# A change to a kernel

A Trainium2 kernel in Tile for eight cores. Each change is traced through the code before it is run; then its result is given, and at the end why.

## The inputs

From the reference program:

~~~python
kernel_name = 'mk_decoder_postln_d1_seqx_r8_0d24fe'
~~~

The reference program's inputs, by name, type and shape, before any split over the cores:

~~~text
x: bfloat16 [16, 100, 128]
ctx_1024: bfloat16 [16, 1444, 128]
L0_attn_Wh: bfloat16 [128, 128]
L0_attn_bh: bfloat16 [128]
L0_attn_Wq: bfloat16 [128, 128]
L0_attn_bq: bfloat16 [128]
L0_attn_Wk: bfloat16 [128, 128]
L0_attn_bk: bfloat16 [128]
L0_attn_Wv: bfloat16 [128, 128]
L0_attn_bv: bfloat16 [128]
L0_attn_beta: bfloat16 [128]
L0_attn_ln_w: bfloat16 [128]
L0_attn_ln_b: bfloat16 [128]
L0_attn_Wo: bfloat16 [128, 128]
L0_attn_bo: bfloat16 [128]
L0_xattn_qln_g: bfloat16 [128]
L0_xattn_qln_b: bfloat16 [128]
L0_xattn_kvln_g: bfloat16 [128]
L0_xattn_kvln_b: bfloat16 [128]
L0_xattn_Wq: bfloat16 [128, 128]
L0_xattn_Wk: bfloat16 [128, 128]
L0_xattn_Wv: bfloat16 [128, 128]
L0_xattn_Wg: bfloat16 [128, 128]
L0_xattn_bg: bfloat16 [128]
L0_xattn_Wo: bfloat16 [128, 128]
L0_ffn_Wr: bfloat16 [128, 8]
L0_ffn_Wg: bfloat16 [8, 128, 512]
L0_ffn_Wu: bfloat16 [8, 128, 512]
L0_ffn_Wd: bfloat16 [8, 512, 128]
~~~

## The kernel

This version passes the check below.

~~~python
import math
import numpy as np
import ml_dtypes
import concourse.tile as tile
from concourse import bass, mybir
N_CORES = 8
NB = 2
NQ = 100
C = 128
NH = 16
KEYS = 1444
NT = 11
REM = KEYS - NT * 128
NE = 8
HID = 512
EPS = 1e-5
HALF = 8 * NQ
DEPTH_SCALE = 1.0 / math.sqrt(12)
F32 = mybir.dt.float32
BF16 = mybir.dt.bfloat16
ALU = mybir.AluOpType
ACT = mybir.ActivationFunctionType
C_ID = 0
C_M144 = 128
C_HM = C_M144 + 144
C_END = C_HM + 4
def _consts():
    a = np.zeros((128, C_END), np.float32)
    a[:, C_ID:C_ID + 128] = np.eye(128)
    j = np.arange(128)
    a[:, C_M144:C_M144 + 128] = (j[:, None] % NH) == (j[None, :] % NH)
    a[:, C_M144 + 128:C_M144 + 144] = (j[:, None] % NH) == np.arange(NH)[None, :]
    for i in range(4):
        a[:, C_HM + i] = ((j % 32) // 8) == i
    return a.astype(ml_dtypes.bfloat16)
def input_shard_spec():
    ax = ("core_a", "core_b", "hbm")
    return {"x": (ax, None, None), "ctx_1024": (ax, None, None)}
def kernel(tc, ins, outs):
    nc = tc.nc
    x, ctx, out = ins["x"], ins["ctx_1024"], outs[0]
    V, S, G, T = nc.vector, nc.scalar, nc.gpsimd, nc.tensor
    consts_d = nc.inline_tensor(_consts())
    from contextlib import ExitStack
    with ExitStack() as es:
        cp = es.enter_context(tc.sbuf_pool(name="cp", bufs=1))
        wk = es.enter_context(tc.sbuf_pool(name="wk", bufs=2))
        pp = es.enter_context(tc.sbuf_pool(name="pp", bufs=4))
        ps = es.enter_context(tc.psum_pool(name="ps", bufs=2))
        def row(name):
            return ins[name][:].unsqueeze(0)
        def col(name):
            return ins[name][:].unsqueeze(1)
        xs = cp.tile([NQ, NB, C], BF16, name="xs")
        nc.sync.dma_start(out=xs[:], in_=x[:, :, :].rearrange("b n c -> n b c"))
        cst = cp.tile([128, C_END], BF16, name="cst")
        S.dma_start(out=cst[:], in_=consts_d[:])
        ident = cst[:, C_ID:C_ID + 128]
        m144 = cst[:, C_M144:C_M144 + 144]
        hmask = cst[:, C_HM:C_HM + 4]
        brow = cp.tile([1, 7, 128], BF16, name="brow")
        BK, BQ, BV, BH, BETA, BO, BG = range(7)
        for i, nm in ((BK, "attn_bk"), (BV, "attn_bv"), (BQ, "attn_bq"), (BH, "attn_bh"), (BETA, "attn_beta")):
            G.dma_start(out=brow[:, i, :], in_=row("L0_" + nm))
        wkvh = cp.tile([128, 3, 128], BF16, name="wkvh")
        wq = cp.tile([128, 128], BF16, name="wq")
        xw = cp.tile([128, 5, 128], BF16, name="xw")
        XQ, XK, XV, XG, XO = range(5)
        cx = cp.tile([128, 23, C], BF16, name="cx")
        wo = cp.tile([128, 128], BF16, name="wo")
        lnw_b = cp.tile([NQ, 128], BF16, name="lnw_b")
        lnb_b = cp.tile([NQ, 128], BF16, name="lnb_b")
        lncol = cp.tile([128, 4], BF16, name="lncol")
        def load_ctx(b, t0, n, eng):
            s0 = 12 * b + t0
            eng.dma_start(out=cx[:, s0:s0 + n, :],
                          in_=ctx[b, 128 * t0:128 * (t0 + n), :].rearrange("(p t) d -> p t d", t=n))
        V.memset(cx[:, 11, :], 0.0)
        nc.sync.dma_start(out=wkvh[:, 0, :], in_=ins["L0_attn_Wk"][:, :])
        nc.sync.dma_start(out=wkvh[:, 1, :], in_=ins["L0_attn_Wv"][:, :])
        nc.sync.dma_start(out=wq[:], in_=ins["L0_attn_Wq"][:, :])
        load_ctx(0, 0, 4, nc.sync)
        nc.sync.dma_start(out=wkvh[:, 2, :], in_=ins["L0_attn_Wh"][:, :])
        nc.sync.dma_start(out=lnw_b[:], in_=ins["L0_attn_ln_w"][:].partition_broadcast(NQ))
        nc.sync.dma_start(out=lnb_b[:], in_=ins["L0_attn_ln_b"][:].partition_broadcast(NQ))
        nc.sync.dma_start(out=xw[:, XK, :], in_=ins["L0_xattn_Wk"][:, :])
        nc.sync.dma_start(out=wo[:], in_=ins["L0_attn_Wo"][:, :])
        nc.sync.dma_start(out=xw[:, XQ, :], in_=ins["L0_xattn_Wq"][:, :])
        nc.sync.dma_start(out=xw[:, XV, :], in_=ins["L0_xattn_Wv"][:, :])
        G.dma_start(out=brow[:, BO, :], in_=row("L0_attn_bo"))
        for i, nm in enumerate(["kvln_g", "kvln_b", "qln_g", "qln_b"]):
            G.dma_start(out=lncol[:, i:i + 1], in_=col("L0_xattn_" + nm))
        G.dma_start(out=brow[:, BG, :], in_=row("L0_xattn_bg"))
        load_ctx(0, 4, 7, nc.sync)
        nc.sync.dma_start(out=xw[:, XG, :], in_=ins["L0_xattn_Wg"][:, :])
        nc.sync.dma_start(out=xw[:, XO, :], in_=ins["L0_xattn_Wo"][:, :])
        nc.sync.dma_start(out=cx[0:REM, 11, :], in_=ctx[0, 128 * NT:KEYS, :])
        nc.sync.dma_start(out=cx[64:64 + REM, 11, :], in_=ctx[1, 128 * NT:KEYS, :])
        load_ctx(1, 0, 11, nc.sync)
        wr = cp.tile([128, NE], BF16, name="wr")
        nc.sync.dma_start(out=wr[:], in_=ins["L0_ffn_Wr"][:, :])
        wg = cp.tile([128, NE, HID], BF16, name="wg")
        wu = cp.tile([128, NE, HID], BF16, name="wu")
        wd = cp.tile([128, NE, HID], BF16, name="wd")
        for h in range(2):
            e = slice(4 * h, 4 * h + 4)
            nc.sync.dma_start(out=wg[:, e, :], in_=ins["L0_ffn_Wg"][e].rearrange("e c h -> c e h"))
            nc.sync.dma_start(out=wu[:, e, :], in_=ins["L0_ffn_Wu"][e].rearrange("e c h -> c e h"))
            nc.sync.dma_start(out=wd[:, e, :].rearrange("p e (t c) -> p e t c", t=4),
                              in_=ins["L0_ffn_Wd"][e].rearrange("e (p t) c -> p e t c", t=4))
        ones = cp.tile([1, 2 * NQ], BF16, name="ones")
        V.memset(ones[:], 1.0)
        vo = cp.tile([NQ, NB, 144], BF16, name="vo")
        V.memset(vo[:, :, 128:144], 1.0)
        tw = cp.tile([1, 4], F32, name="tw")
        S.activation(tw[:, 0:1], ones[:, 0:1], ACT.Sigmoid)
        vext = cp.tile([128, 24, NH, 9], BF16, name="vext")
        V.memset(vext[:, 0:11, :, 8], 1.0)
        V.memset(vext[:, 12:23, :, 8], 1.0)
        for s_, k0 in ((11, 0), (23, 64)):
            G.memset(vext[:, s_, :, :], 0.0)
            G.memset(vext[k0:k0 + REM, s_, :, 8], 1.0)
        xhT = cp.tile([128, 23, 128], BF16, name="xhT")
        neghalf = cp.tile([128, 4], F32, name="neghalf")
        V.memset(neghalf[:], -0.5)
        epsc = cp.tile([128, 2], F32, name="epsc")
        V.memset(epsc[:, 0:1], EPS)
        V.memset(epsc[:, 1:2], EPS * EPS / (1.0 + EPS))
        Pb = [cp.tile([128, HALF + 28], BF16, name="P%d" % i) for i in range(4)]
        for i in range(4):
            G.memset(Pb[i][:, HALF:HALF + 28], 0.0)
        def psm(nm="mm", shape=(128, 512), dt=F32):
            return ps.tile(list(shape), dt, name=nm, tag="mm", bufs=2)
        def psp(nm="pp", shape=(128, 512), dt=F32):
            return ps.tile(list(shape), dt, name=nm, tag="pp", bufs=1)
        def pss():
            return ps.tile([128, 2, 512], F32, name="ss", tag="ss")
        def bn(src, nm):
            st = wk.tile([NQ, 6], F32, name="st" + nm)
            mv = wk.tile([NQ, 2], F32, name="mv" + nm)
            V.bn_stats(st[:], src)
            V.bn_aggr(mv[:], st[:])
            return mv
        def rsqrt(dst, var, eps):
            p, n = var.shape[0], var.shape[1]
            ve = wk.tile([128, 4], F32, name="ve")
            G.tensor_scalar_add(ve[0:p, 0:n], var, eps)
            G.tensor_tensor(out=dst, in0=ve[0:p, 0:n], in1=neghalf[0:p, 0:n], op=ALU.pow)
        xT = cp.tile([128, NB, NQ], BF16, name="xT")
        ks = cp.tile([NQ, NB, 128], BF16, name="ks")
        qT = cp.tile([128, NB, NQ], BF16, name="qT")
        hw = cp.tile([NQ, NB, 128], F32, name="hw")
        hb = cp.tile([NQ, NB, 128], F32, name="hb")
        hmf = cp.tile([128, 4], F32, name="hmf")
        wkm = cp.tile([128, 4, 128], BF16, name="wkm")
        A = cp.tile([128, 4, 512], BF16, name="A")
        wT = cp.tile([128, 3, 128], BF16, name="wT")
        lnf = cp.tile([128, 4], F32, name="lnf")
        Us = [[cp.tile([128, 400], BF16, name="U%d%d" % (b, g)) for g in range(4)] for b in range(NB)]
        x1s = [cp.tile([NQ, 128], F32, name="x1_%d" % b) for b in range(NB)]
        gates = [cp.tile([NQ, 128], F32, name="gate%d" % b) for b in range(NB)]
        x2s = [cp.tile([NQ, 128], F32, name="x2_%d" % b) for b in range(NB)]
        x2bs = [cp.tile([NQ, 128], BF16, name="x2b_%d" % b) for b in range(NB)]
        x2Ts = [cp.tile([128, NQ], BF16, name="x2T_%d" % b) for b in range(NB)]
        xcs = [cp.tile([128, NE, NQ], BF16, name="xc_%d" % b) for b in range(NB)]
        D = {}
        def phase_a(b):
            xb = xs[:, b, :]
            p2 = psm()
            T.matmul(p2[:, 0:144], lhsT=ks[:, b, :], rhs=vo[:, b, :], start=True, stop=True)
            M = wk.tile([128, 144], BF16, name="M")
            V.tensor_mul(M[:], p2[:, 0:144], m144)
            yield "kv"
            p3 = psm()
            T.matmul(p3[0:NQ, 0:144], lhsT=qT[:, b, :], rhs=M[:], start=True, stop=True)
            yield "num"
            r = wk.tile([NQ, 16], F32, name="rden")
            V.reciprocal(r[:], p3[0:NQ, 128:144])
            at = wk.tile([NQ, 128], F32, name="at")
            V.tensor_mul(at[:].rearrange("p (m h) -> p m h", h=NH),
                         p3[0:NQ, 0:128].rearrange("p (m h) -> p m h", h=NH),
                         r[:].unsqueeze(1).to_broadcast([NQ, 8, NH]))
            mv = bn(at[:], "a")
            rs = wk.tile([NQ, 1], F32, name="rsa")
            rsqrt(rs[:], mv[:, 1:2], EPS)
            yield "stat"
            if b:
                yield
            V.scalar_tensor_tensor(at[:], in0=at[:], scalar=mv[:, 0:1], in1=hw[:, b, :],
                                   op0=ALU.subtract, op1=ALU.mult)
            yield "stt"
            gt = wk.tile([NQ, 128], BF16, name="gt")
            V.scalar_tensor_tensor(gt[:], in0=at[:], scalar=rs[:], in1=hb[:, b, :], op0=ALU.mult, op1=ALU.add)
            yield "gt"
            p4 = psm()
            T.matmul(p4[0:NQ, 0:128], lhsT=ones[:, 0:NQ], rhs=brow[:, BO, :], start=True, stop=False)
            pg = psm("gTp", (128, NQ), BF16)
            T.transpose(pg[:], gt[:], ident[0:NQ, 0:NQ])
            yield "T"
            gT = wk.tile([128, NQ], BF16, name="gT")
            V.tensor_copy(gT[:], pg[:])
            yield "gT"
            T.matmul(p4[0:NQ, 0:128], lhsT=gT[:], rhs=wo[:], start=False, stop=True)
            yield "wo"
            y = wk.tile([NQ, 128], F32, name="ya")
            V.scalar_tensor_tensor(y[:], in0=p4[0:NQ, 0:128], scalar=0.0, in1=xb, op0=ALU.max, op1=ALU.add)
            yield from phase_a2(b, y)
        def phase_a2(b, y):
            mv = bn(y[:], "b")
            r2 = wk.tile([NQ, 2], F32, name="r2")
            rsqrt(r2[:, 0:1], mv[:, 1:2], EPS * EPS / (1.0 + EPS))
            rsqrt(r2[:, 1:2], mv[:, 1:2], EPS)
            yield "stat2"
            if b:
                yield
            z = wk.tile([NQ, 128], BF16, name="z")
            V.tensor_scalar(z[:], y[:], mv[:, 0:1], r2[:, 0:1], op0=ALU.subtract, op1=ALU.mult)
            yield "z"
            pz = psm("zTp", (128, NQ), BF16)
            T.transpose(pz[:], z[:], ident[0:NQ, 0:NQ])
            yield "zT"
            qn = wk.tile([128, NQ], BF16, name="qn")
            V.tensor_scalar(qn[:], pz[:], lnf[:, 2:3], lnf[:, 3:4], op0=ALU.mult, op1=ALU.add)
            D["a", b] = (y, mv, r2, qn)
            yield "qn"
        def make_u(b):
            qn = D["a", b][3]
            ups = []
            for g in range(4):
                up = psm()[:] if g < 2 or b else pss()[:, 0, :] if g == 2 else psp()[:]
                for i in range(4):
                    T.matmul(up[:, NQ * i:NQ * i + NQ], lhsT=A[:, g, 128 * i:128 * i + 128], rhs=qn[:],
                             start=True, stop=True)
                if b == 0 and g % 2 == 0:
                    S.copy(out=Us[b][g][:], in_=up[:, 0:400])
                else:
                    V.tensor_copy(Us[b][g][:], up[:, 0:400])
                yield
        def phase_b(b):
            y, mv, r2, qn = D["a", b]
            V.tensor_scalar(x1s[b][:], y[:], mv[:, 0:1], r2[:, 1:2], op0=ALU.subtract, op1=ALU.mult)
            p6 = psm()
            T.matmul(p6[0:NQ, 0:128], lhsT=ones[:, 0:NQ], rhs=brow[:, BG, :], start=True, stop=False)
            T.matmul(p6[0:NQ, 0:128], lhsT=qn[:], rhs=wT[:, 1, :], start=False, stop=True)
            yield
            yield
            S.activation(gates[b][:], p6[0:NQ, 0:128], ACT.Tanh, scale=0.5)
            G.tensor_scalar(gates[b][:], gates[b][:], 1.0, 0.5, op0=ALU.add, op1=ALU.mult)
            yield
        groups = {0: (0, 2), 6: (2, 2), 1: (4, 4), 2: (8, 4), 3: (12, 4), 4: (16, 4), 5: (20, 3)}
        def pbn(gi, t):
            t0, n = groups[gi]
            if t == 0:
                D["p", gi] = (wk.tile([128, 4, 6], F32, name="cst6"), wk.tile([128, 4, 2], F32, name="cmv", bufs=3),
                              wk.tile([128, 4], F32, name="crs", bufs=3))
            if t < n:
                V.bn_stats(D["p", gi][0][:, t, :], cx[:, t0 + t, :])
        def paggr(gi):
            t0, n = groups[gi]
            st, mv, rs = D["p", gi]
            for t in range(n):
                V.bn_aggr(mv[:, t, :], st[:, t, :])
            rsqrt(rs[:, 0:n], mv[:, 0:n, 1], EPS)
        def pnorm(gi, ts, eng):
            t0, n = groups[gi]
            st, mv, rs = D["p", gi]
            if ("xh", gi) not in D:
                D["xh", gi] = wk.tile([128, 4, 128], BF16, name="xh")
            xh = D["xh", gi]
            for t in ts:
                if t < n:
                    eng.tensor_scalar(xh[:, t, :], cx[:, t0 + t, :], mv[:, t, 0:1], rs[:, t:t + 1],
                                      op0=ALU.subtract, op1=ALU.mult)
        def ptrans(gi):
            t0, n = groups[gi]
            pt = psp("xhTp", (128, 4, 128), BF16)
            for t in range(n):
                T.transpose(pt[:, t, :], D["xh", gi][:, t, :], ident)
                if t == n - 1:
                    V.tensor_scalar(xhT[:, t0:t0 + n, :], pt[:, 0:n, :], lnf[:, 0:1], lnf[:, 1:2],
                                    op0=ALU.mult, op1=ALU.add)
                    if gi == 2:
                        V.memset(xhT[:, 11, REM:64], 0.0)
                        V.memset(xhT[:, 11, 64 + REM:128], 0.0)
                yield
        def vproj(gi):
            t0, n = groups[gi]
            pv = psp()
            for t in range(n):
                T.matmul(pv[:, 128 * t:128 * t + 128], lhsT=xhT[:, t0 + t, :], rhs=wT[:, 0, :], start=True, stop=True)
                if t < n - 1:
                    yield
            m = 3 if gi == 2 else n
            V.tensor_copy(vext[:, t0:t0 + m, :, 0:8],
                          pv[:, 0:128 * m].rearrange("p (t h e) -> p t h e", h=NH, e=8))
            if gi == 2:
                for s_, k0 in ((11, 0), (23, 64)):
                    V.tensor_copy(vext[k0:k0 + REM, s_, :, 0:8],
                                  pv[k0:k0 + REM, 384:512].rearrange("p (h e) -> p h e", e=8))
            yield
        SC = 1.0 / math.sqrt(8.0)
        def score(k, slot, half, parts):
            P = Pb[k % 4]
            sp = pss()
            for g2 in range(2):
                for (b, k0, kn) in parts:
                    T.matmul(sp[k0:k0 + kn, g2, 0:400], lhsT=xhT[:, slot, k0:k0 + kn],
                             rhs=Us[b][2 * half + g2][:], start=True, stop=True, tile_position=(0, k0))
            S.activation(P[:, 0:HALF].rearrange("p (g c) -> p g c", g=2), sp[:, :, 0:400], ACT.Exp, scale=SC)
        def apply(k, slot, half, parts):
            P = Pb[k % 4]
            for (b, k0, kn) in parts:
                vs = 23 if k0 else slot
                for h in range(8):
                    hh = 8 * half + h
                    T.matmul(acc[:, b, 9 * hh:9 * hh + 9], lhsT=P[:, NQ * h:NQ * h + 128],
                             rhs=vext[:, vs, hh, :], start=(k == 0 and h == 0),
                             stop=(slot == (11 if b == 0 else 22)), skip_group_check=True)
        def layernorm(y, dsts):
            mv = bn(y, "c")
            rs = wk.tile([NQ, 1], F32, name="rsc")
            rsqrt(rs[:], mv[:, 1:2], EPS)
            yield 2
            for d in dsts:
                V.tensor_scalar(d, y, mv[:, 0:1], rs[:], op0=ALU.subtract, op1=ALU.mult)
        def post_attn(b):
            ac = wk.tile([NQ, 144], F32, name="ac")
            V.tensor_copy(ac[:], acc[0:NQ, b, :])
            t9 = ac[:].rearrange("q (h e) -> q h e", e=9)
            r = wk.tile([NQ, NH], F32, name="rx")
            V.reciprocal(r[:], t9[:, :, 8])
            yg = wk.tile([NQ, NH, 8], F32, name="yg")
            V.tensor_mul(yg[:], t9[:, :, 0:8], r[:].unsqueeze(2).to_broadcast([NQ, NH, 8]))
            yb = wk.tile([NQ, 128], BF16, name="yb")
            V.tensor_mul(yb[:], yg[:].rearrange("q h e -> q (h e)"), gates[b][:])
            yield 1
            py = psm("yTp", (128, NQ), BF16)
            T.transpose(py[:], yb[:], ident[0:NQ, 0:NQ])
            yield 0
            yT = wk.tile([128, NQ], BF16, name="yT")
            V.tensor_copy(yT[:], py[:])
            yield 1
            po = psm()
            T.matmul(po[0:NQ, 0:128], lhsT=yT[:], rhs=wT[:, 2, :], start=True, stop=True)
            yield 0
            y = wk.tile([NQ, 128], F32, name="yx")
            V.tensor_add(y[:], po[0:NQ, 0:128], x1s[b][:])
            yield from layernorm(y[:], [x2bs[b][:], x2s[b][:]])
            yield 1
        def route(b):
            px = psm("x2Tp", (128, NQ), BF16)
            T.transpose(px[:], x2bs[b][:], ident[0:NQ, 0:NQ])
            yield 0
            V.tensor_copy(x2Ts[b][:], px[:])
            yield 1
            pr = psm()
            T.matmul(pr[0:NQ, 0:NE], lhsT=x2Ts[b][:], rhs=wr[:], start=True, stop=True)
            yield 0
            mx = wk.tile([NQ, 8], F32, name="mx")
            V.max(mx[:], pr[0:NQ, 0:NE])
            nm = wk.tile([NQ, 1], F32, name="nmx")
            V.tensor_scalar(nm[:], mx[:, 0:1], mx[:, 1:2], -0.5, op0=ALU.add, op1=ALU.mult)
            mk = wk.tile([NQ, NE], F32, name="mk")
            V.tensor_scalar(mk[:], pr[0:NQ, 0:NE], mx[:, 1:2], 0.5 * DEPTH_SCALE, op0=ALU.is_ge, op1=ALU.mult)
            yield 1
            th = wk.tile([NQ, NE], F32, name="th")
            S.activation(th[:], pr[0:NQ, 0:NE], ACT.Tanh, bias=nm[:])
            yield 1
            cw = wk.tile([NQ, NE], BF16, name="cw")
            V.scalar_tensor_tensor(cw[:], in0=th[:], scalar=1.0, in1=mk[:], op0=ALU.add, op1=ALU.mult)
            dg = wk.tile([NQ, NE, NQ], BF16, name="dg")
            for k in range(2):
                V.tensor_mul(dg[:, 4 * k:4 * k + 4, :], ident[0:NQ, 0:NQ].unsqueeze(1).to_broadcast([NQ, 4, NQ]),
                             cw[:, 4 * k:4 * k + 4].unsqueeze(2).to_broadcast([NQ, 4, NQ]))
                yield 1
                pc = psm()
                T.matmul(pc[:, 0:400], lhsT=x2bs[b][:], rhs=dg[:, 4 * k:4 * k + 4, :].rearrange("q e n -> q (e n)"),
                         start=True, stop=True)
                yield 0
                dst = xcs[b][:, 4 * k:4 * k + 4, :].rearrange("c e n -> c (e n)")
                if b == 1:
                    S.copy(out=dst, in_=pc[:, 0:400])
                else:
                    V.tensor_copy(dst, pc[:, 0:400])
                yield 1
        def lagged(g):
            for lag in g:
                for _ in range((lag or 0) + 1):
                    yield
        mine = [cp.tile([NQ, C], BF16, name="mine%d" % b) for b in range(NB)]
        class Ffn:
            def __init__(self, b, po):
                self.b, self.po, self.ps, self.h = b, po, {}, {}
            def g(self, e, slot=None):
                if slot is None:
                    t = pss()
                    slot = (t[:, 0, :], t[:, 1, :])
                self.ps[e] = slot
                for t in range(4):
                    T.matmul(slot[0][:, NQ * t:NQ * t + NQ], lhsT=wg[:, e, t::4], rhs=x2Ts[self.b][:],
                             start=True, stop=True)
            def u(self, e):
                for t in range(4):
                    T.matmul(self.ps[e][1][:, NQ * t:NQ * t + NQ], lhsT=wu[:, e, t::4], rhs=xcs[self.b][:, e, :],
                             start=True, stop=True)
            def gu(self, e, slot=None):
                self.g(e, slot)
                self.u(e)
            def silu(self, e):
                self.s = wk.tile([128, 400], BF16, name="sg", bufs=4)
                S.activation(self.s[:], self.ps[e][0][:, 0:400], ACT.Silu)
                self.h[e] = self.s
            def mul(self, e):
                hh = wk.tile([128, 400], BF16, name="hh", bufs=4)
                V.tensor_mul(hh[:], self.h[e][:], self.ps[e][1][:, 0:400])
                self.h[e] = hh
            def mul_pool(self, e):
                ub = wk.tile([128, 400], BF16, name="ub", bufs=3)
                S.copy(out=ub[:], in_=self.ps[e][1][:, 0:400])
                hh = wk.tile([128, 400], BF16, name="hh", bufs=4)
                G.tensor_mul(hh[:], self.h[e][:], ub[:])
                self.h[e] = hh
            def down(self, e):
                for t in range(4):
                    T.matmul(self.po[0:NQ, 0:128], lhsT=self.h[e][:, NQ * t:NQ * t + NQ],
                             rhs=wd[:, e, 128 * t:128 * t + 128],
                             start=(e == 0 and t == 0), stop=(e == NE - 1 and t == 3))
            def finish(self):
                y = wk.tile([NQ, 128], F32, name="yf")
                V.tensor_add(y[:], self.po[0:NQ, 0:128], x2s[self.b][:])
                yield from layernorm(y[:], [mine[self.b][:]])
        def weights_a():
            for i in range(4):
                S.mul(wkm[:, i, :], xw[:, XK, :], hmf[:, i:i + 1])
        def weights_b():
            for gp in range(2):
                pa = pss()
                for g2 in range(2):
                    g = 2 * gp + g2
                    T.matmul(pa[:, g2, :], lhsT=xw[32 * g:32 * g + 32, XQ, :],
                             rhs=wkm[32 * g:32 * g + 32, :, :].rearrange("p i d -> p (i d)"),
                             start=True, stop=True, tile_position=(32 * g, 0))
                S.copy(out=A[:, 2 * gp:2 * gp + 2, :], in_=pa[:])
        def weights_c(ks_):
            pt = psm("wTp", (128, 3, 128), BF16)
            for k in ks_:
                T.transpose(pt[:, k, :], xw[:, (XV, XG, XO)[k], :], ident)
            V.tensor_copy(out=wT[:, ks_[0]:ks_[-1] + 1, :],
                          in_=pt[:, ks_[0]:ks_[-1] + 1, :])
        def pull(g, n=1):
            for _ in range(n):
                if next(g, "end") == "end":
                    return
        def chain(*gs):
            for g in gs:
                yield from g
        man = es.enter_context(tc.manual_schedule())
        jk = ps.tile([128, 512], F32, name="junk", tag="acc", bufs=1)
        def warm(n):
            for _ in range(n):
                T.matmul(jk[:, 0:128], lhsT=cst[:, 0:128], rhs=cst[:, 0:128], start=True, stop=True)
        ptx = psm("xTp", (128, NB, NQ), BF16)
        for b in range(NB):
            T.transpose(ptx[:, b, :], xs[:, b, :], ident[0:NQ, 0:NQ])
        V.tensor_copy(xT[:], ptx[:])
        V.tensor_copy(hmf[:], hmask)
        pkv = [pss() for b in range(NB)]
        def proj(o, b, wi, rows):
            for j, rr in enumerate(rows):
                T.matmul(o, lhsT=ones[:, 0:NQ], rhs=brow[:, rr, :], start=(j == 0), stop=False)
            T.matmul(o, lhsT=xT[:, b, :], rhs=wkvh[:, wi, :], start=False, stop=True)
            return o
        ko = proj(pkv[0][0:NQ, 0, 0:128], 0, 0, [BK])
        S.activation(ks[:, 0, :], ko, ACT.Sigmoid)
        vp = psm("vp")
        proj(vp[0:NQ, 0:128], 0, 1, [BV])
        V.tensor_copy(vo[:, 0, 0:128], vp[0:NQ, 0:128])
        pq = psp("pq")
        T.matmul(pq[:, 0:200], lhsT=brow[:, BQ, :], rhs=ones[:], start=True, stop=False)
        T.matmul(pq[:, 0:200], lhsT=wq[:], rhs=xT[:].rearrange("c b q -> c (b q)"), start=False, stop=True)
        S.activation(qT[:].rearrange("c b q -> c (b q)"), pq[:, 0:200], ACT.Sigmoid)
        pbn(0, 0)
        p2 = psm()
        T.matmul(p2[:, 0:144], lhsT=ks[:, 0, :], rhs=vo[:, 0, :], start=True, stop=True)
        M = wk.tile([128, 144], BF16, name="M")
        V.tensor_mul(M[:], p2[:, 0:144], m144)
        h0 = proj(pkv[1][0:NQ, 0, 0:128], 0, 2, [BH, BETA])
        hb0 = wk.tile([NQ, 128], BF16, name="hb0", bufs=1)
        V.tensor_mul(hb0[:], h0, lnb_b[:])
        p3 = psm()
        T.matmul(p3[0:NQ, 0:144], lhsT=qT[:, 0, :], rhs=M[:], start=True, stop=True)
        r = wk.tile([NQ, 16], F32, name="rden")
        V.reciprocal(r[:], p3[0:NQ, 128:144])
        aa = wk.tile([NQ, 128], F32, name="at")
        V.tensor_mul(aa[:].rearrange("p (m h) -> p m h", h=NH),
                     p3[0:NQ, 0:128].rearrange("p (m h) -> p m h", h=NH),
                     r[:].unsqueeze(1).to_broadcast([NQ, 8, NH]))
        V.tensor_mul(hw[:, 0, :], h0, lnw_b[:])
        mva = bn(aa[:], "a")
        k1 = proj(pkv[0][0:NQ, 0, 0:128], 1, 0, [BK])
        ph = psm("hbTp", (128, NQ), BF16)
        T.transpose(ph[:], hb0[:], ident[0:NQ, 0:NQ])
        hbT = wk.tile([128, NQ], BF16, name="hbT", bufs=1)
        S.copy(out=hbT[:], in_=ph[:])
        S.activation(ks[:, 1, :], k1, ACT.Sigmoid)
        rs = wk.tile([NQ, 1], F32, name="rsa")
        rsqrt(rs[:], mva[:, 1:2], EPS)
        at_ = wk.tile([NQ, 128], BF16, name="atb", bufs=1)
        V.scalar_tensor_tensor(at_[:], in0=aa[:], scalar=mva[:, 0:1], in1=hw[:, 0, :],
                               op0=ALU.subtract, op1=ALU.mult)
        pP2 = psp("pP2")
        T.matmul(pP2[0:NQ, 0:128], lhsT=ones[:, 0:NQ], rhs=brow[:, BO, :], start=True, stop=False)
        T.matmul(pP2[0:NQ, 0:128], lhsT=hbT[:], rhs=wo[:], start=False, stop=True)
        P2 = wk.tile([NQ, 128], F32, name="P2", bufs=1)
        S.copy(out=P2[:], in_=pP2[0:NQ, 0:128])
        weights_a()
        pg = psm("gTp", (128, NQ), BF16)
        T.transpose(pg[:], at_[:], ident[0:NQ, 0:NQ])
        gT = wk.tile([128, NQ], BF16, name="gT")
        V.tensor_copy(gT[:], pg[:])
        p4 = psm()
        T.matmul(p4[0:NQ, 0:128], lhsT=gT[:], rhs=wo[:], start=True, stop=True)
        pbn(0, 1)
        paggr(0)
        ya = wk.tile([NQ, 128], F32, name="ya")
        V.scalar_tensor_tensor(ya[:], in0=p4[0:NQ, 0:128], scalar=rs[:], in1=P2[:], op0=ALU.mult, op1=ALU.add)
        V.scalar_tensor_tensor(ya[:], in0=ya[:], scalar=0.0, in1=xs[:, 0, :], op0=ALU.max, op1=ALU.add)
        a0 = phase_a2(0, ya)
        S.activation(tw[:, 1:2], epsc[0:1, 0:1], ACT.Exp)
        weights_b()
        pull(a0)
        V.tensor_copy(lnf[:], lncol[:])
        V.tensor_scalar_mul(lnf[:, 2:3], lnf[:, 2:3], (1.0 + EPS) ** -0.5)
        pnorm(0, [0, 1], V)
        weights_c([0])
        warm(8)
        pull(a0)
        for _ in ptrans(0):
            pass
        pull(a0)
        warm(3)
        pull(a0)
        for _ in vproj(0):
            pass
        pbn(6, 0)
        pbn(6, 1)
        paggr(6)
        for _ in make_u(0):
            pass
        a1 = phase_a(1)
        steps = []
        for t in range(NT):
            for half in range(2):
                steps.append((t, half, [(0, 0, 128)]))
        for half in range(2):
            steps.append((11, half, [(0, 0, 64), (1, 64, 64)]))
        for t in range(NT):
            for half in range(2):
                steps.append((12 + t, half, [(1, 0, 128)]))
        fill = {}
        def at(k, g, n=100):
            for i in range(k, k + n):
                fill.setdefault(i, []).append(g)
        def call(f, *args):
            f(*args)
            yield
        def twice(g):
            while next(g, "end") != "end":
                next(g, "end")
                yield
        def vh1():
            vh = psm("vh")
            for (c0, wi, rows) in ((0, 1, [BV]), (128, 2, [BH, BETA])):
                proj(vh[0:NQ, c0:c0 + 128], 1, wi, rows)
            V.tensor_copy(vo[:, 1, 0:128], vh[0:NQ, 0:128])
            V.tensor_mul(hw[:, 1, :], vh[0:NQ, 128:256], lnw_b[:])
            V.tensor_mul(hb[:, 1, :], vh[0:NQ, 128:256], lnb_b[:])
        a1 = phase_a(1)
        at(0, call(pnorm, 6, [0, 1], V), 1)
        at(1, twice(ptrans(6)), 1)
        for t in range(4):
            at(t // 2, call(pbn, 1, t), 1)
        at(1, call(paggr, 1), 1)
        at(2, twice(vproj(6)), 1)
        at(2, call(vh1), 1)
        at(3, call(pnorm, 1, [0], G), 1)
        at(3, a1, 1)
        at(4, call(pnorm, 1, [1, 2, 3], V), 1)
        p1 = ptrans(1)
        for t in range(4):
            at(5 + t // 3, p1, 1)
        at(4, chain(a1, make_u(1)))
        at(7, twice(vproj(1)), 3)
        at(12, call(weights_c, [1, 2]))
        at(24, phase_b(0))
        at(30, phase_b(1))
        for g in range(2, 6):
            j = 8 * g
            e = 2 if g == 2 else 0
            for t in range(4):
                at(j - 13 + e + t // 2, call(pbn, g, t), 1)
            at(j - 12 + e, call(paggr, g), 1)
            for t in range(4):
                at(j - 11 + e + t, call(pnorm, g, [t], G if t < 3 else V), 1)
            at(j - 7 + e, ptrans(g), 4)
            at(j - 3 + e, vproj(g) if g > 2 else twice(vproj(g)), 4)
        at(26, lagged(chain(post_attn(0), route(0))))
        for k, st in enumerate(steps):
            score(k, *st)
            if k == 1:
                acc = ps.tile([128, 2, 144], F32, name="acc", tag="acc", bufs=1)
            if k >= 2:
                apply(k - 2, *steps[k - 2])
            for g in fill.get(k, []):
                pull(g)
        for k in (44, 45):
            apply(k, *steps[k])
        for k in range(46, 90):
            for g in fill.get(k, []):
                pull(g)
        every = [cp.tile([NQ, N_CORES, C], BF16, name="every%d" % b) for b in range(NB)]
        with tc.collective(replica_groups=[list(range(8))], shared_outs=[e[:] for e in every], sems=2) as cc:
            def send(b):
                cc.remote_dma_broadcast_einops(every[b][:], mine[b][:], remote_sem=cc.sems[b],
                                               repeat="R p f -> S p R f")
            def store(b):
                cc.wait_inc(cc.sems[b], 16, acquire=[every[b][:]])
                o = out[b::2, :, :].rearrange("r n c -> n r c")
                nc.sync.dma_start(out=o[0:96], in_=every[b][0:96])
                S.dma_start(out=o[96:NQ], in_=every[b][96:NQ])
            S.activation(tw[:, 3:4], epsc[0:1, 0:1], ACT.Silu)
            f0 = Ffn(0, psp("facc0"))
            c1 = chain(post_attn(1), route(1))
            def c(n=1):
                pull(c1, n)
            f0.gu(0)
            f0.gu(1)
            c()
            f0.silu(0)
            c(2)
            f0.silu(1)
            c(2)
            f0.mul(0)
            f0.mul(1)
            f0.gu(2)
            f0.down(0)
            f0.gu(3)
            f0.down(1)
            c()
            f0.silu(2)
            f0.mul_pool(2)
            c(2)
            c()
            f0.silu(3)
            c()
            f0.gu(4)
            c()
            f0.mul_pool(3)
            f0.down(2)
            f0.gu(5)
            c()
            f0.silu(4)
            c(2)
            f0.mul_pool(4)
            c()
            f0.silu(5)
            f0.down(3)
            f0.gu(6)
            c(3)
            f0.mul_pool(5)
            f0.silu(6)
            f0.mul(6)
            f0.down(4)
            f0.gu(7)
            f0.silu(7)
            f0.mul(7)
            f1 = Ffn(1, ps.tile([128, 512], F32, name="facc1", tag="acc", bufs=1))
            f1.gu(0)
            f0.down(5)
            f0.down(6)
            f1.gu(1)
            f0.down(7)
            fin = f0.finish()
            f1.gu(2, (psm()[:], psm()[:]))
            for e in range(NE):
                f1.silu(e)
                f1.mul(e)
                if e == 1:
                    pull(fin)
                if e == 3:
                    pull(fin)
                    send(0)
                f1.down(e)
                if e + 3 < NE:
                    f1.gu(e + 3, (psm()[:], psm()[:]) if e % 3 == 2 else None)
                if e == 6:
                    store(0)
            for _ in f1.finish():
                pass
            send(1)
            store(1)
~~~

## The check

Each version is built for the chip and then run in the instruction-level simulator with its race detector on. The run must end, and the outputs must be finite and agree with the reference within bounds. A version can fail by a data race, a semaphore race, a deadlock, NaN or inf, wrong values, a read of memory that it has not written, or a refusal by the build. The simulator fills memory that was never written with NaN and refuses most reads of bytes that still belong to an earlier tile. Tile gives a tile its slot at its first write; tiles of one tag take their slots in the order in which the code first writes them, while other ready work may be reordered; a deadlock over slots is found when the kernel is built. The race detector takes semaphore waits and drains, with what follows from them, as order. Queue order serves between TensorE's matmuls and transposes, except in the row-tile case below; on another engine it does not order a compute instruction's write after an earlier compute instruction's read, whatever the distance. It also counts as data races, when nothing orders them, two engines on one PSUM bank and 32-partition quadrant, reads included; two matmuls from different row tiles of one tiling mode into one bank and quadrant; and two Pool instructions in which different Q7 cores both read or both write the same 16 partitions, the cores being counted from each operand's start partition. A wait on an engine's compute instruction covers its earlier compute instructions. Most reads of SBUF or PSUM bytes last written under another tensor's name are refused, padding included.

## Change 1, to the kernel above

~~~diff
--- before.py
+++ after.py
@@ -162,7 +162,8 @@
         x2s = [cp.tile([NQ, 128], F32, name="x2_%d" % b) for b in range(NB)]
         x2bs = [cp.tile([NQ, 128], BF16, name="x2b_%d" % b) for b in range(NB)]
         x2Ts = [cp.tile([128, NQ], BF16, name="x2T_%d" % b) for b in range(NB)]
-        xcs = [cp.tile([128, NE, NQ], BF16, name="xc_%d" % b) for b in range(NB)]
+        xcs = [cp.tile([128, NE, NQ], BF16, name="xc_0")]
+        cws = [cp.tile([NQ, NE], F32, name="cw_%d" % b) for b in range(NB)]
         D = {}
         def phase_a(b):
             xb = xs[:, b, :]
@@ -323,7 +324,9 @@
             yield 2
             for d in dsts:
                 V.tensor_scalar(d, y, mv[:, 0:1], rs[:], op0=ALU.subtract, op1=ALU.mult)
-        def post_attn(b):
+        def psa(nm="ch", shape=(128, 512), dt=F32):
+            return ps.tile(list(shape), dt, name=nm, tag="acc", bufs=1)
+        def post_attn(b, pst):
             ac = wk.tile([NQ, 144], F32, name="ac")
             V.tensor_copy(ac[:], acc[0:NQ, b, :])
             t9 = ac[:].rearrange("q (h e) -> q h e", e=9)
@@ -333,83 +336,87 @@
             V.tensor_mul(yg[:], t9[:, :, 0:8], r[:].unsqueeze(2).to_broadcast([NQ, NH, 8]))
             yb = wk.tile([NQ, 128], BF16, name="yb")
             V.tensor_mul(yb[:], yg[:].rearrange("q h e -> q (h e)"), gates[b][:])
-            yield 1
-            py = psm("yTp", (128, NQ), BF16)
+            yield
+            py = pst("yTp", (128, NQ), BF16)
             T.transpose(py[:], yb[:], ident[0:NQ, 0:NQ])
-            yield 0
             yT = wk.tile([128, NQ], BF16, name="yT")
             V.tensor_copy(yT[:], py[:])
-            yield 1
-            po = psm()
+            yield
+            po = pst("wop")
             T.matmul(po[0:NQ, 0:128], lhsT=yT[:], rhs=wT[:, 2, :], start=True, stop=True)
-            yield 0
             y = wk.tile([NQ, 128], F32, name="yx")
             V.tensor_add(y[:], po[0:NQ, 0:128], x1s[b][:])
-            yield from layernorm(y[:], [x2bs[b][:], x2s[b][:]])
-            yield 1
-        def route(b):
-            px = psm("x2Tp", (128, NQ), BF16)
+            yield
+            mv = bn(y[:], "c")
+            rs = wk.tile([NQ, 1], F32, name="rsc")
+            rsqrt(rs[:], mv[:, 1:2], EPS)
+            yield
+            V.tensor_scalar(x2bs[b][:], y[:], mv[:, 0:1], rs[:], op0=ALU.subtract, op1=ALU.mult)
+            yield
+            px = pst("x2Tp", (128, NQ), BF16)
             T.transpose(px[:], x2bs[b][:], ident[0:NQ, 0:NQ])
-            yield 0
             V.tensor_copy(x2Ts[b][:], px[:])
-            yield 1
-            pr = psm()
+            yield
+            V.tensor_scalar(x2s[b][:], y[:], mv[:, 0:1], rs[:], op0=ALU.subtract, op1=ALU.mult)
+            pr = pst("lgp")
             T.matmul(pr[0:NQ, 0:NE], lhsT=x2Ts[b][:], rhs=wr[:], start=True, stop=True)
-            yield 0
+            yield
+            lg = wk.tile([NQ, NE], F32, name="lg")
+            V.tensor_copy(lg[:], pr[0:NQ, 0:NE])
             mx = wk.tile([NQ, 8], F32, name="mx")
-            V.max(mx[:], pr[0:NQ, 0:NE])
+            V.max(mx[:], lg[:])
             nm = wk.tile([NQ, 1], F32, name="nmx")
             V.tensor_scalar(nm[:], mx[:, 0:1], mx[:, 1:2], -0.5, op0=ALU.add, op1=ALU.mult)
             mk = wk.tile([NQ, NE], F32, name="mk")
-            V.tensor_scalar(mk[:], pr[0:NQ, 0:NE], mx[:, 1:2], 0.5 * DEPTH_SCALE, op0=ALU.is_ge, op1=ALU.mult)
-            yield 1
+            V.tensor_scalar(mk[:], lg[:], mx[:, 1:2], 0.5 * DEPTH_SCALE, op0=ALU.is_ge, op1=ALU.mult)
+            yield
             th = wk.tile([NQ, NE], F32, name="th")
-            S.activation(th[:], pr[0:NQ, 0:NE], ACT.Tanh, bias=nm[:])
-            yield 1
-            cw = wk.tile([NQ, NE], BF16, name="cw")
-            V.scalar_tensor_tensor(cw[:], in0=th[:], scalar=1.0, in1=mk[:], op0=ALU.add, op1=ALU.mult)
+            S.activation(th[:], lg[:], ACT.Tanh, bias=nm[:])
+            V.scalar_tensor_tensor(cws[b][:], in0=th[:], scalar=1.0, in1=mk[:], op0=ALU.add, op1=ALU.mult)
+            yield
+        def scale_x(b):
             dg = wk.tile([NQ, NE, NQ], BF16, name="dg")
             for k in range(2):
                 V.tensor_mul(dg[:, 4 * k:4 * k + 4, :], ident[0:NQ, 0:NQ].unsqueeze(1).to_broadcast([NQ, 4, NQ]),
-                             cw[:, 4 * k:4 * k + 4].unsqueeze(2).to_broadcast([NQ, 4, NQ]))
-                yield 1
+                             cws[b][:, 4 * k:4 * k + 4].unsqueeze(2).to_broadcast([NQ, 4, NQ]))
+                yield
                 pc = psm()
                 T.matmul(pc[:, 0:400], lhsT=x2bs[b][:], rhs=dg[:, 4 * k:4 * k + 4, :].rearrange("q e n -> q (e n)"),
                          start=True, stop=True)
-                yield 0
-                dst = xcs[b][:, 4 * k:4 * k + 4, :].rearrange("c e n -> c (e n)")
-                if b == 1:
-                    S.copy(out=dst, in_=pc[:, 0:400])
-                else:
-                    V.tensor_copy(dst, pc[:, 0:400])
-                yield 1
+                V.tensor_copy(xcs[b][:, 4 * k:4 * k + 4, :].rearrange("c e n -> c (e n)"), pc[:, 0:400])
+                yield
         def lagged(g):
-            for lag in g:
-                for _ in range((lag or 0) + 1):
+            for n, _ in enumerate(g):
+                yield
+                if n == 3:
                     yield
         mine = [cp.tile([NQ, C], BF16, name="mine%d" % b) for b in range(NB)]
         class Ffn:
-            def __init__(self, b, po):
-                self.b, self.po, self.ps, self.h = b, po, {}, {}
-            def g(self, e, slot=None):
-                if slot is None:
-                    t = pss()
-                    slot = (t[:, 0, :], t[:, 1, :])
+            def __init__(self, b, late):
+                self.b, self.late, self.ps, self.h = b, late, {}, {}
+                if late:
+                    self.y = x2s[b]
+                else:
+                    self.po = psp("facc")
+            def g(self, e, slot):
                 self.ps[e] = slot
                 for t in range(4):
                     T.matmul(slot[0][:, NQ * t:NQ * t + NQ], lhsT=wg[:, e, t::4], rhs=x2Ts[self.b][:],
                              start=True, stop=True)
             def u(self, e):
                 for t in range(4):
-                    T.matmul(self.ps[e][1][:, NQ * t:NQ * t + NQ], lhsT=wu[:, e, t::4], rhs=xcs[self.b][:, e, :],
-                             start=True, stop=True)
+                    T.matmul(self.ps[e][1][:, NQ * t:NQ * t + NQ], lhsT=wu[:, e, t::4],
+                             rhs=x2Ts[self.b][:] if self.late else xcs[self.b][:, e, :], start=True, stop=True)
             def gu(self, e, slot=None):
+                if slot is None:
+                    t = pss()
+                    slot = (t[:, 0, :], t[:, 1, :])
                 self.g(e, slot)
                 self.u(e)
             def silu(self, e):
-                self.s = wk.tile([128, 400], BF16, name="sg", bufs=4)
-                S.activation(self.s[:], self.ps[e][0][:, 0:400], ACT.Silu)
-                self.h[e] = self.s
+                s = wk.tile([128, 400], BF16, name="sg", bufs=4)
+                S.activation(s[:], self.ps[e][0][:, 0:400], ACT.Silu)
+                self.h[e] = s
             def mul(self, e):
                 hh = wk.tile([128, 400], BF16, name="hh", bufs=4)
                 V.tensor_mul(hh[:], self.h[e][:], self.ps[e][1][:, 0:400])
@@ -421,14 +428,33 @@
                 G.tensor_mul(hh[:], self.h[e][:], ub[:])
                 self.h[e] = hh
             def down(self, e):
+                po = (psa("dn") if e % 2 == 0 else psp("dn")) if self.late else self.po
                 for t in range(4):
-                    T.matmul(self.po[0:NQ, 0:128], lhsT=self.h[e][:, NQ * t:NQ * t + NQ],
+                    T.matmul(po[0:NQ, 0:128], lhsT=self.h[e][:, NQ * t:NQ * t + NQ],
                              rhs=wd[:, e, 128 * t:128 * t + 128],
-                             start=(e == 0 and t == 0), stop=(e == NE - 1 and t == 3))
-            def finish(self):
+                             start=(t == 0 and (self.late or e == 0)), stop=(t == 3 and (self.late or e == NE - 1)))
+                self.h[e] = po
+            def add(self, e):
+                y = wk.tile([NQ, 128], F32, name="yl", bufs=2)
+                V.scalar_tensor_tensor(y[:], in0=self.h[e][0:NQ, 0:128], scalar=cws[self.b][:, e:e + 1],
+                                       in1=self.y[:], op0=ALU.mult, op1=ALU.add)
+                self.y = y
+            def residual(self):
                 y = wk.tile([NQ, 128], F32, name="yf")
                 V.tensor_add(y[:], self.po[0:NQ, 0:128], x2s[self.b][:])
-                yield from layernorm(y[:], [mine[self.b][:]])
+                self.y = y
+            def stats(self):
+                self.mv = bn(self.y[:], "c")
+                self.rs = wk.tile([NQ, 1], F32, name="rsc")
+                rsqrt(self.rs[:], self.mv[:, 1:2], EPS)
+            def norm(self):
+                V.tensor_scalar(mine[self.b][:], self.y[:], self.mv[:, 0:1], self.rs[:], op0=ALU.subtract, op1=ALU.mult)
+            def final(self):
+                mv = bn(self.y[:], "c")
+                sd = wk.tile([NQ, 1], F32, name="sd")
+                S.activation(sd[:], mv[:, 1:2], ACT.Sqrt, bias=epsc[0:NQ, 0:1])
+                V.reciprocal(sd[:], sd[:])
+                V.tensor_scalar(mine[self.b][:], self.y[:], mv[:, 0:1], sd[:], op0=ALU.subtract, op1=ALU.mult)
         def weights_a():
             for i in range(4):
                 S.mul(wkm[:, i, :], xw[:, XK, :], hmf[:, i:i + 1])
@@ -592,8 +618,8 @@
         at(4, chain(a1, make_u(1)))
         at(7, twice(vproj(1)), 3)
         at(12, call(weights_c, [1, 2]))
-        at(24, phase_b(0))
-        at(30, phase_b(1))
+        at(14, phase_b(0))
+        at(22, phase_b(1))
         for g in range(2, 6):
             j = 8 * g
             e = 2 if g == 2 else 0
@@ -604,7 +630,7 @@
                 at(j - 11 + e + t, call(pnorm, g, [t], G if t < 3 else V), 1)
             at(j - 7 + e, ptrans(g), 4)
             at(j - 3 + e, vproj(g) if g > 2 else twice(vproj(g)), 4)
-        at(26, lagged(chain(post_attn(0), route(0))))
+        at(25, lagged(chain(post_attn(0, psm), scale_x(0))))
         for k, st in enumerate(steps):
             score(k, *st)
             if k == 1:
@@ -629,73 +655,75 @@
                 nc.sync.dma_start(out=o[0:96], in_=every[b][0:96])
                 S.dma_start(out=o[96:NQ], in_=every[b][96:NQ])
             S.activation(tw[:, 3:4], epsc[0:1, 0:1], ACT.Silu)
-            f0 = Ffn(0, psp("facc0"))
-            c1 = chain(post_attn(1), route(1))
+            f0, f1 = Ffn(0, False), Ffn(1, True)
+            c1 = post_attn(1, psa)
             def c(n=1):
                 pull(c1, n)
-            f0.gu(0)
+            def mm2():
+                return (psm()[:], psm()[:])
+            f0.gu(0, mm2())
+            c()
             f0.gu(1)
-            c()
             f0.silu(0)
-            c(2)
+            c()
+            f0.gu(2)
             f0.silu(1)
-            c(2)
             f0.mul(0)
+            c()
+            f0.silu(2)
+            f0.gu(3, mm2())
+            f0.down(0)
+            c()
             f0.mul(1)
-            f0.gu(2)
-            f0.down(0)
-            f0.gu(3)
+            f0.gu(4)
             f0.down(1)
-            c()
-            f0.silu(2)
-            f0.mul_pool(2)
-            c(2)
-            c()
             f0.silu(3)
-            c()
-            f0.gu(4)
-            c()
             f0.mul_pool(3)
+            f0.mul(2)
+            f0.gu(5)
             f0.down(2)
-            f0.gu(5)
-            c()
             f0.silu(4)
-            c(2)
-            f0.mul_pool(4)
+            c()
+            f0.mul(4)
             c()
             f0.silu(5)
+            f0.gu(6, mm2())
             f0.down(3)
-            f0.gu(6)
-            c(3)
-            f0.mul_pool(5)
+            f0.down(4)
+            c()
+            f0.gu(7)
+            f0.mul(5)
             f0.silu(6)
+            f0.down(5)
+            c()
             f0.mul(6)
-            f0.down(4)
-            f0.gu(7)
             f0.silu(7)
-            f0.mul(7)
-            f1 = Ffn(1, ps.tile([128, 512], F32, name="facc1", tag="acc", bufs=1))
+            c()
             f1.gu(0)
-            f0.down(5)
+            f0.mul_pool(7)
             f0.down(6)
-            f1.gu(1)
+            f1.gu(1, mm2())
+            f1.silu(0)
+            f1.mul(0)
             f0.down(7)
-            fin = f0.finish()
-            f1.gu(2, (psm()[:], psm()[:]))
+            f0.residual()
+            f0.stats()
+            f1.gu(2)
             for e in range(NE):
-                f1.silu(e)
-                f1.mul(e)
+                if e + 1 < NE:
+                    f1.silu(e + 1)
                 if e == 1:
-                    pull(fin)
-                if e == 3:
-                    pull(fin)
+                    f0.norm()
                     send(0)
                 f1.down(e)
+                if e + 1 < NE:
+                    f1.mul(e + 1)
+                f1.add(e)
                 if e + 3 < NE:
-                    f1.gu(e + 3, (psm()[:], psm()[:]) if e % 3 == 2 else None)
+                    f1.gu(e + 3, mm2() if e % 3 == 1 else None)
                 if e == 6:
                     store(0)
-            for _ in f1.finish():
-                pass
+                    S.activation(tw[:, 2:3], epsc[0:1, 0:1], ACT.Sqrt)
+            f1.final()
             send(1)
             store(1)
~~~

### Trace

1. Hunks in order.
 - `xcs` shrinks to one tile, and `cws` adds two F32 [100, 8] tiles.
 - `psa` allocates PSUM from tag "acc" (bufs=1). `post_attn(b, pst)` absorbs the routing, and `lg` is a new wk tile.
 - `scale_x` uses tag "mm". `lagged` takes a new lag pattern.
 - `Ffn` takes `late`, its `down` uses tags "acc"/"pp", and `add`, `residual`, `stats`, `norm`, `final` are new (tiles `yl`, `sd`).
 - `phase_b` moves to k=14 and k=22, and `post_attn(0)` to k=25.
 - The tail is reordered: `mm2` slots, tags "ss" and "mm", `send`/`store` positions, a Sqrt into `tw[:, 2:3]`.

2. One `xcs` tile. Is `xcs[1]` ever indexed? `scale_x(0)` is the only call. `rhs=x2Ts[self.b][:] if self.late else xcs[self.b][:, e, :]` evaluates `xcs` only for f0 (b=0). Closed. SBUF: 1600 bytes per partition go; `cws` 64, `yl` 1024, `lg` 64 and `sd` a few bytes come, so there is no growth.

3. `phase_b(0)` at k=14. Who writes `wT[:, 1, :]`? `at(12, call(weights_c, [1, 2]))` runs at k=12. `D["a", 0]` was set before the steps.
 For `phase_b(1)` at k=22, phase_a(1) counts kv at k=3, num 4, stat 5, blank 6, stt 7, gt 8, T 9, gT 10, wo 11, stat2 12, blank 13, z 14, zT 15, qn 16. So `D["a", 1]` exists at k=16, and `make_u(1)` takes k=17 to 20. Closed.

4. Tag "mm" has two slots; can the earlier `p6` starve it? `p6` is written at k=14 and read by the Tanh at k=16. The dangerous span is k=9 to 12, when `p4` and `pg` hold both slots; `p4` is read at k=12 by the step after "wo", which is ahead of `weights_c` in the fill list. At k=15 `pz` takes the second slot. At k=16 `qn` reads `pz` and the Tanh reads `p6`. At k=17 both are free. For b=1, `p6` lives k=22 to 24 beside no other "mm" user, and `post_attn(0)` starts at k=25. No cycle.

5. Does `post_attn(0)` at k=25 read an unfinished `acc[:, 0, :]`? Steps 22 and 23 are slot 11. At k=25 `apply(23)` (half 1, heads 8 to 15) is issued before `for g in fill.get(k, [])`. So the last b=0 matmul precedes the `V.tensor_copy(ac[:], acc[0:NQ, b, :])`, and Tile orders the copy against both neighbours in that bank. `apply(24)` at k=26 writes b=1 columns without a start flag, so no bits are cleared. `gates[0]` and `x1s[0]` date from k=16 and k=14. Closed.

6. `lagged` trips: post_attn yields 9 times, scale_x 4 times, plus one extra blank after n=3. That is 14 turns, k=25 to 38, and the loops run to k=89. So `xcs[0]`, `x2Ts[0]` and `x2s[0]` are complete before `f0`. Within it, only `pr` crosses a yield, one "mm" slot of two.

7. `post_attn(1, psa)` on one slot. Pull 1 reads `acc`; pull 2 writes "yTp" in the same slot, waiting for `acc`'s accessors, all issued already. "wop", "x2Tp" and "lgp" each have a V reader issued before the next is written; "lgp" is read by `V.tensor_copy(lg[:], pr[0:NQ, 0:NE])` in pull 8. Every read region is fully written by its own matmul or transpose. Does the tail make enough pulls? The `c()` calls follow gu(0), silu(0), mul(0), down(0), silu(4), mul(4), down(4), down(5), silu(7): nine, matching the nine yields. `x2Ts[1]` comes in pull 6, `x2s[1]` in pull 7, `cws[1]` in pull 9, all before `f1.gu(0)` and `f1.add(0)`.

8. Tail slots for f0.
 - "mm": gu(0), then gu(3) after silu(0) and mul(0), then gu(6) after silu(3) and the copy in `mul_pool(3)`, then f1.gu(1) after silu(6) and mul(6).
 - "ss": gu(1), gu(2); gu(4) after mul(1); gu(5) after mul(2); gu(7) after mul(4); f1.gu(0) after mul(5); f1.gu(2) after `mul_pool(7)`.
 Each release is issued before the reuse, so TensorE never waits for something queued behind it.

9. The f1 loop. e=0: gu(3) takes the "ss" tile of gu(0), whose mul(0) is done. e=1: gu(4) takes "mm" from gu(1), mul(1) done at e=0. e=2: gu(5) takes gu(2)'s "ss", mul(2) done at e=1. e=3: gu(6) takes gu(3)'s. e=4: gu(7) takes "mm" from gu(4), mul(4) done at e=3. e=7: no silu, mul or gu, only down(7) and add(7). Closed.

10. `sg` and `hh` with four slots. `hh` order is 0, 1, 3, 2, 4, 5, 6, 7, then f1. The fifth needs down(0), the sixth down(1), the seventh down(2), the eighth down(3), f1's first down(4); each is issued earlier. `sg` follows in the same way: silu(4) needs mul(0), and `mul_pool(3)` is issued ahead of silu(7).

11. `down` for f1: even e in "acc", odd e in "pp". Does e=1 overwrite `facc`? `f0.residual()` reads `facc` before the loop, and "dn" at e=1 waits for it. down(2) follows add(0), down(3) follows add(1). Each late group begins with t==0 as start, and holds its bank alone, so the zero-region rule of the Trainium skill's PSUM page is satisfied. `self.h[e] = po` replaces the hidden tile only after its last use.

12. Algebra: u is now unscaled and `add` computes `po * cw + y`, starting from `x2s[1]`. The weight multiplied u linearly before, one factor per token and expert, so the sum is the same. `DEPTH_SCALE` stays in `mk`.

13. Operand legality of `add`: in0 in PSUM, in1 and scalar in SBUF, partition 0 starts; one PSUM tensor input, as that page requires. `yl` with two slots: add(e) reuses the tile of add(e-2), last read by add(e-1). The dg product mixes bf16 `ident` and F32 `cws`; the VectorE page says it computes in FP32 internally, and `hb0` already mixes F32 with bf16.

14. `final`: Sqrt of variance plus EPS, then VectorE reciprocal, the form the ScalarE page recommends in place of Rsqrt. `epsc[0:NQ, 0:1]` was memset at the start. `tw[:, 2:3]` has no other user. silu(7) is issued ahead of `store(0)` at e=6, so only the Sqrts queue behind that wait. `mvc`/`rsc`: f0.stats takes the third tile, whose predecessor post_attn(0) is finished; `norm` at e=1 comes before final's bn.

15. Sends: `f0.norm()` writes `mine[0]` before `send(0)`, `final` writes `mine[1]` before `send(1)`, and each store waits on its own semaphore with `acquire`. The order send(0), store(0), send(1), store(1) is kept.

16. No fault stands. The riskiest new access is the chain of short tiles through the single "acc" slot straight after `acc`; it closes on `V.tensor_copy(ac[:], acc[0:NQ, b, :])` in pull 1 and on the lone V reader of each later tile. The next is the k=25 read, closed by `apply(k - 2, ...)` standing ahead of the fills. The forecast is a pass.

Verdict before the run: it passes the check (chance of passing: 88 in 100).

### Result

The version passed the check.

## Why change 1 passed

A near version read memory that it had not written, or went out of bounds:

~~~text
concourse.bass_interp.WorkerFailure: Worker process crashed during simulation: 1 (exit code 1), 2 (exit code 1), 3 (exit code 1), 4 (exit code 1), 5 (exit code 1), 6 (exit code 1), 7 (exit code 1), 8 (exit code 1)
Worker 1 raised RuntimeError: Attempt to read data for sbuf tensor gate0_207 (id: 52) accessed memory that's uninitialized
(The other workers' errors are in this exception's `raised`, and on stderr.)
~~~

From that version to this one:

~~~diff
--- before.py
+++ after.py
@@ -454,5 +454,6 @@
                 sd = wk.tile([NQ, 1], F32, name="sd")
                 S.activation(sd[:], mv[:, 1:2], ACT.Sqrt, bias=epsc[0:NQ, 0:1])
-                V.tensor_scalar(mine[self.b][:], self.y[:], mv[:, 0:1], sd[:], op0=ALU.subtract, op1=ALU.divide)
+                V.reciprocal(sd[:], sd[:])
+                V.tensor_scalar(mine[self.b][:], self.y[:], mv[:, 0:1], sd[:], op0=ALU.subtract, op1=ALU.mult)
         def weights_a():
             for i in range(4):
@@ -618,6 +619,6 @@
         at(7, twice(vproj(1)), 3)
         at(12, call(weights_c, [1, 2]))
-        at(24, phase_b(0))
-        at(30, phase_b(1))
+        at(14, phase_b(0))
+        at(22, phase_b(1))
         for g in range(2, 6):
             j = 8 * g
~~~

It holds because every read that moved earlier still follows its writer in program order. The read that decides between the two versions is `gates[0]`. `phase_b(0)` yields twice before the Tanh, so its third pull fills the gate: started at k=14, that is k=16. `at(25, lagged(chain(post_attn(0, psm), scale_x(0))))` reads it in the first pull, at k=25, in `V.tensor_mul(yb[:], ..., gates[b][:])`.

The near version kept `at(24, phase_b(0))`, so the gate was written at k=26, one step after the read. Tile derives dependencies from the order of the code; a read with no earlier write has nothing to wait for. The message names the tile, `gate0_207`, as uninitialized. The near diff also replaces an `ALU.divide`, which does not touch that tile.

In the kernel before the change, `post_attn(0)` started at k=26, where `phase_b(0)` stands earlier in the fill list, so the write came first in the same step.

The other early read, `acc[0:NQ, b, :]` at k=25, is safe because `apply(k - 2, *steps[k - 2])` issues `apply(23)`, the last b=0 group, before that step's fills. `gates[1]` is written at k=24 and read only in the tail. The deciding rule comes from the code and the message.

On a chip. No chip run of this version is shown, and a pass in the simulator leaves that open.

The trace in hindsight. Step 5 decided it: `gates[0]` at k=16, `x1s[0]` at k=14, both before k=25.

False steps:
- Step 1, "`send`/`store` positions": only `send(0)` moves, from e=3 to e=1; `store(0)` stays at e=6.
- Step 4, "k=9 to 12, when `p4` and `pg` hold both slots": `pg` is last read at k=10, so both are held at k=9 and 10 only.
- Step 14, "the form the ScalarE page recommends": that page gives the reciprocal first, then Sqrt; `final` does the reverse.
- Step 14, "only the Sqrts queue behind that wait": the `S.dma_start` of `store(1)` does too.

The pass settles the doubts about the slots and values in this simulator.

To carry over. When a generator pulled once per step is started earlier, count its yields and those of each producer generator, and check that every tile it reads is written at an earlier step, or earlier in the same step.
